# Two-block attention: biased cross-attention with MLP, then windowed gated attention

A Trainium2 kernel in raw Bass, and a series of changes to it. Each change is traced through the code, then its result is given.

The kernel handles the batch in groups of two sequences: block 0 does sixteen-head attention in eight units per group and an MLP, and block 1 does windowed attention in eight units and a gated, normalised output. Every piece of work is a step with an engine, a named semaphore and a list of tokens, and pieces are emitted in the order of a fractional place. order() keeps one list per engine and name in creation order, models each step with LENGTH and picks the next head that can start, the lowest place first. Steps on the tensor engine write eight PSUM banks, and a bank returns when its reading step gives it back. Weights pass through staging areas that later serve as the softmax buffers soft and softT and the MLP's hid, and free lists carry the tokens that guard each reuse.

## The inputs

The reference program's inputs, by name, type and shape:

~~~text
x: float32 [64, 128, 256]
ctx_1024: float32 [64, 128, 256]
L0_xattn_ln_q_g: float32 [256]
L0_xattn_ln_q_b: float32 [256]
L0_xattn_ln_k_g: float32 [256]
L0_xattn_ln_k_b: float32 [256]
L0_xattn_ln_v_g: float32 [256]
L0_xattn_ln_v_b: float32 [256]
L0_xattn_Wq: float32 [16, 64, 256]
L0_xattn_Wk: float32 [16, 64, 256]
L0_xattn_Wv: float32 [16, 64, 256]
L0_xattn_fc_w: float32 [256, 1024]
L0_xattn_fc_b: float32 [256]
L0_xattn_rel_bias: float32 [1023]
L0_xattn_ln2_g: float32 [256]
L0_xattn_ln2_b: float32 [256]
L0_xattn_W1: float32 [1024, 256]
L0_xattn_b1: float32 [1024]
L0_xattn_W2: float32 [256, 1024]
L0_xattn_b2: float32 [256]
L1_xattn_Wq: float32 [256, 256]
L1_xattn_bq: float32 [256]
L1_xattn_Wk: float32 [256, 16]
L1_xattn_bk: float32 [16]
L1_xattn_Wv: float32 [256, 16]
L1_xattn_bv: float32 [16]
L1_xattn_Wo: float32 [256, 256]
L1_xattn_bo: float32 [256]
L1_xattn_Wg: float32 [512, 256]
L1_xattn_bg: float32 [256]
L1_xattn_rms_w: float32 [256]
~~~

## The kernel

This version passes the check below. Parts that the changes do not touch are left out, as marked.

~~~python
from contextlib import ExitStack
import numpy as np
import concourse.bass as bass
from concourse import mybir
F32 = mybir.dt.float32
F32R = mybir.dt.float32r
ALU = mybir.AluOpType
ACT = mybir.ActivationFunctionType
P = 128
HI, LO = 0, 1
BANKS, BANK = 8, 512
class Bank:
    tile, giver = None, None
    def __getitem__(self, key):
        return self.tile[key]
    def give(self, token):
        self.giver = token
class Step:
    def __init__(self, engine, name, value, by, work, after, place):
        self.engine, self.name, self.value, self.by, self.work = engine, name, value, by, work
        self.after, self.place = after, place
class Steps:
    ENGINES = ("sync", "tensor", "vector", "scalar", "gpsimd")
    TABLE = {"gelu": "gelu", "exps0": "exp", "exps1": "exp", "tanh": "exp"}
    LENGTH = dict(
        x_turned=0.43, c_turned=0.43, rawc_turned=0.43, h_turned=0.43, x2_turned=0.43, proj_qk=1.31, proj_v=1.31,
        proj_kv1=1.2, proj_q1=1.75, scores=1.0, scores1=0.45, probs0_turned=0.43, probs1_turned=0.43, pv=1.0,
        pv1=1.0, fc=1.35, w1=1.35, w2=1.45, out_mm=2.6, center=0.43,
score_max0=0.85, score_max1=0.85, neg_max0=0.08, neg_max1=0.08, sum_inv0=0.1, sum_inv1=0.1, k_out=0.8, v_out=0.6, probs0_out_v=0.6, probs1_out_v=0.6, o_lo=0.6, x_lo=0.6, c_lo=0.6, h_lo=0.6,
        hid_hi=0.6, hid_lo=1.15, o1_out=0.33, k1_out=0.25, ag=0.6, gate=0.15, x_hat=0.4, x1=0.6, x2=0.6,
        ln0_stats=0.6, ln2_stats=0.3, x_norm=0.33, c_norm=0.33, h_norm=0.33, kblock_lo=1.05, q1_lo=1.6,
        exps0=1.7, exps1=1.7, q_out=0.72, probs0_out_s=0.48, probs1_out_s=0.48, o_hi=0.48, x_hi=0.48, c_hi=0.48, h_hi=0.48, hid_out=0.72, gelu=2.25,
        q1_out=1.43, x2_out=0.48, rawc_copy=0.48, tanh=0.31, square=0.4, y_out=0.26,
        norm_a0=1.0, norm_a1=1.0, kblock=1.0, vpad=0.33, mix=0.69, rrms=0.46, ln0_rstd=0.96, ln2_rstd=0.63,
        x_plus_fcb=1.23, x1_plus_b2=1.23, raw0=5.0, raw1=5.0, raw2=5.0, raw3=5.0, raw4=5.0, consts=14.0, cols_in=2.2, bias_mm=3.3, folded=0.85, wo_wg=0.85, bcol_made=0.2, bias=0.1, filled=1.6, selected=1.0,
        w_hi=1.0, w_lo=1.2, load_x0=2.5, load_x1=2.5, load_c=2.5, store=2.5)
    TABLE_LOAD = 1.3
    HANDOVER = 0.15
    PATIENCE = 0.0
    ISSUE = 0.1
    def __init__(self, nc, ctx, tiles):
        self.nc, self.ctx, self.tiles = nc, ctx, tiles
        self.sem, self.count, self.engine_of = {}, {}, {}
        self.steps = []
        self.queue = {e: [] for e in self.ENGINES}
        self.place = 0.0
    def step(self, engine, name, work, after=(), by=1):
        if name not in self.sem:
            self.sem[name] = self.ctx.enter_context(self.nc.semaphore(name))
            self.count[name], self.engine_of[name] = 0, engine
        assert self.engine_of[name] == engine
        self.count[name] += by
        after = [token for token in after if token is not None]
        self.steps.append(Step(engine, name, self.count[name], by, work, after, self.place))
        return name, self.count[name]
    def order(self):
        ends, clock, table = {}, dict.fromkeys(self.ENGINES, 0.0), None
        lines = {e: {} for e in self.ENGINES}
        for s in self.steps:
            lines[s.engine].setdefault(s.name, []).append(s)
# ... lines 61 to 65 left out
        def ready(s):
            at = 0.0
            for token in s.after:
# ... lines 69 to 73 left out
                elif token in ends:
                    at = max(at, ends[token] + self.HANDOVER)
                else:
                    return None
            return at
        left = len(self.steps)
        while left:
            pick = None
            for e in self.ENGINES:
# ... lines 83 to 86 left out
                start = max(clock[e], min(at for at, _ in heads))
                at, s = min(((at, s) for at, s in heads if at <= start + self.PATIENCE), key=lambda h: h[1].place)
                if pick is None or start < pick[0]:
                    pick = start, max(start, at), s
# ... lines 91 to 98 left out
            ends[token] = start + length
            clock[s.engine] = start + (self.ISSUE if s.engine == "sync" else length)
            waits = []
            for t in s.after:
# ... lines 103 to 114 left out
    def load(self, name, work, after=()):
        return self.step("sync", name, work, after, by=16)
# ... lines 117 to 124 left out
def two_block_xattn(nc, t):
    NBATCH, SEQ, D = t["x"].shape
    GROUP = 2
    NG = NBATCH // GROUP
    KD = D // P
    TOK = GROUP * SEQ
    F = t["wq_t"].shape[1]
    H0 = 16
    HS = F // H0
    NC_F = F // P
    QUAD = BANK // SEQ
    NQ = H0 // QUAD
    QC = QUAD * HS // P
    QW = QUAD * HS
    H1 = 16
    HD = D // H1
    HPC = P // HD
    NU1 = H1 // QUAD
    WINDOW_HALF = 64
    EPS0, EPS1 = 1e-5, 1e-6
    SCALE0, SCALE1 = float(HS) ** -0.5, float(HD) ** -0.5
    MASKED = -1e30
    LOWEST = -3.0e38
    assert SEQ == P and D == 256
    with ExitStack() as ctx:
        S = Steps(nc, ctx, [ctx.enter_context(nc.psum_tensor(f"bank{i}", [P, BANK], F32)) for i in range(BANKS)])
        step, load = S.step, S.load
        def sb(name, shape, dt=F32):
            return ctx.enter_context(nc.sbuf_tensor(name, shape, dt))
# ... lines 154 to 163 left out
        NORMS = 4
# ... lines 165 to 184 left out
        X = sb("X", [P, 2, GROUP, D])
        C = sb("C", [P, GROUP, D])
        NT = 4
# ... lines 188 to 200 left out
        V = sb("V", [P, 2, GROUP, QW])
        OT = sb("OT", [P, 2, GROUP, QC, SEQ], F32R)
        NS = 4
# ... lines 204 to 210 left out
        HH = NC_F // 2
# ... lines 212 to 214 left out
        UW = QUAD * HD
# ... lines 216 to 221 left out
        VSTEP = UW + HD
# ... lines 223 to 227 left out
        Y = sb("Y", [P, D])
        sumsq = sb("sumsq", [P, 1])
        rrms = sb("rrms", [P, 1])
        def f32(ap):
            return ap.bitcast(F32)
        def mm3(pe, out, stat, mov, first, last, **kw):
            pe.matmul(out, stat(LO), mov(HI), start=first, stop=False, **kw)
            pe.matmul(out, stat(HI), mov(LO), start=False, stop=False, **kw)
            return pe.matmul(out, stat(HI), mov(HI), start=False, stop=last, **kw)
        LOADS, SETUP = -90.0, -80.0
        S.place = -100.0
        cols_in = load("cols_in", lambda sp: sp.dma_start(cols[:], t["cols"]))
        def by_chunk(ap):
            return ap.rearrange("(k p) n -> p k n", p=P)
        consts = None
        for dst, src in ((relb[:], t["rel"]), (rows[:], t["rows"].partition_broadcast(P)),
                         (wkv1[:], by_chunk(t["wkv1"])), (wq1[:], by_chunk(t["wq1"])),
                         (wog[:, :, 0:D], by_chunk(t["wo"])), (wgx[:], by_chunk(t["wg"][D:2 * D, :]))):
            S.place = LOADS + 1.0
            consts = load("consts", lambda sp, dst=dst, src=src: sp.dma_start(dst, src))
        S.place = SETUP
        def pool_consts(pool):
# ... lines 250 to 255 left out
            return pool.memset(vpad[:], 0.0)
        filled = step("gpsimd", "filled", pool_consts)
        def pool_select(pool):
            pool.affine_select(out=ident[:], in_=ident[:], compare_op=ALU.not_equal, fill=1.0, base=0,
# ... lines 260 to 264 left out
            return pool.affine_select(out=block_of[:], in_=block_of[:], compare_op=ALU.is_ge, fill=0.0, base=0,
                                      pattern=[[-HD, HPC]], channel_multiplier=1)
        selected = step("gpsimd", "selected", pool_select, [filled])
        def pool_select2(pool):
            pool.affine_select(out=winb[:], in_=winb[:], compare_op=ALU.is_ge, fill=MASKED,
                               base=WINDOW_HALF, pattern=[[-1, SEQ]], channel_multiplier=1)
            return pool.affine_select(out=block_of[:], in_=block_of[:], compare_op=ALU.is_ge, fill=0.0,
                                      base=HD - 1, pattern=[[HD, HPC]], channel_multiplier=-1)
        masks = step("gpsimd", "selected", pool_select2, [selected])
        heads_made = step("gpsimd", "selected", lambda p: p.tensor_tensor(
            head_of[:], block_of[:, 0:QUAD], block_of[:, QUAD:2 * QUAD], ALU.add), [masks])
        stage = [buf.rearrange("p i n -> p (i n)") for buf in (
# ... lines 277 to 280 left out
        stage_free, stage_used = [None] * 5, [None] * 5
        bias_done, split = {}, {}
        def prepare(name, slot, src, dst, gain=None, shift=None, out_bank=None, n=0):
            buf = stage[slot]
            use, S.place = S.place, LOADS
            raw = load(f"raw{slot}", lambda sp: sp.dma_start(
                buf if len(src.shape) == 2 else buf.rearrange("p (c n) -> p c n", c=src.shape[1]), src),
                [stage_free[slot], stage_used[slot]])
            used, S.place = None, use
            if gain is None:
                hi = step("scalar", "w_hi", lambda a: a.copy(dst(HI), buf), [raw])
                lo = step("vector", "w_lo", lambda v: v.tensor_tensor(
                    dst(LO), buf, f32(dst(HI)), ALU.subtract), [raw, hi])
            else:
                def bias_mm(pe):
                    for c in range(NC_F):
                        last = pe.matmul(out_bank[:, c:c + 1], buf[:, c * P:(c + 1) * P], shift,
                                         start=(n == 0 and c == 0), stop=(n == KD - 1), skip_group_check=True)
                    return last
                used = bias_done[name] = step("tensor", "bias_mm", bias_mm, [raw, cols_in, out_bank])
                hi = step("scalar", "w_hi", lambda a: a.activation(
                    dst(HI), buf, ACT.Identity, scale=gain), [raw, cols_in])
                lo = step("vector", "w_lo", lambda v: v.scalar_tensor_tensor(
                    dst(LO), buf, gain, f32(dst(HI)), ALU.mult, ALU.subtract), [raw, cols_in, hi])
            stage_free[slot], stage_used[slot] = lo, used
            split[name] = lo
        def from_norm(name, i, w, src, bias, slots):
            bank = Bank()
            for n in range(KD):
                prepare(name, slots[n], t[src][n * P:(n + 1) * P, :], lambda part, n=n: w[:, part, n, :],
                        gains[i][:, n:n + 1], shifts[i][:, n:n + 1], bank, n)
            if name == "w1":
                made = step("vector", "bias", lambda v: v.tensor_tensor(
                    bias[:], bank[:, 0:NC_F], bias[:], ALU.add), [bias_done[name], cols_in])
            else:
                made = step("vector", "bias", lambda v: v.tensor_copy(bias[:], bank[:, 0:NC_F]), [bias_done[name]])
            bank.give(made)
            bias_done[name] = made
        def plain(name, w, src, slots):
            half = NC_F // 2
            for n in range(2):
                prepare(name, slots[n], t[src][n * half * P:(n + 1) * half * P, :].rearrange("(c p) n -> p c n", p=P),
                        lambda part, n=n: w[:, part, n * half:(n + 1) * half, :].rearrange("p c n -> p (c n)"))
        from_norm("wq", 0, wq, "wq_t", bq, (SOFT0, SOFTT0))
        from_norm("wk", 1, wk, "wk_t", bk, (HID, SOFTT1))
        from_norm("wv", 2, wv, "wv_t", bv, (SOFT1, SOFT0))
        LOADS, S.place = LOADS + 2.0, 0.5
        plain("wfc", wfc, "fc_t", (SOFTT0, HID))
        S.place = 6.0
        from_norm("w1", 3, w1, "w1_t", b1, (SOFTT1, SOFT1))
        plain("w2", w2, "w2_t", (HID, SOFTT1))
        S.place = 4.0
        bcol = x1[:, 0, :, 0:P]
        bank = Bank()
        token = None
        col_read = [None, None]
        for c in range(NC_F):
            made = step("vector", "bcol_made", lambda v, c=c: v.tensor_scalar(
                bcol[:, c % 2, :], ones[:], bv[:, c:c + 1], None, ALU.mult),
                [filled, bias_done["wv"], col_read[c % 2]])
            def fold(pe, c=c, bank=bank):
                pe.matmul(bank[:, 0:D], bcol[:, c % 2, :], f32(wfc[:, HI, c, :]), start=(c == 0), stop=False)
                return pe.matmul(bank[:, 0:D], bcol[:, c % 2, :], f32(wfc[:, LO, c, :]), start=False,
                                 stop=(c == NC_F - 1))
            col_read[c % 2] = token = step("tensor", "folded", fold, [made, split["wfc"], bank])
        fcb_ready = step("vector", "bias", lambda v, bank=bank: v.tensor_tensor(
            fcb[:], bank[:, 0:D], fcb[:], ALU.add), [token, consts])
        bank.give(fcb_ready)
        S.place = 7.0
        wo_t, wga = stage[SOFT1][:, 0:KD * D], stage[SOFT1][:, KD * D:2 * KD * D]
        got = [load(f"raw{SOFT1}", lambda sp, dst=dst, src=src: sp.dma_start(
            dst.rearrange("p (k n) -> p k n", k=KD), by_chunk(src)), [stage_free[SOFT1], stage_used[SOFT1]])
            for dst, src in ((wo_t, t["wo_t"]), (wga, t["wg"][0:D, :]))][-1:]
        for i in range(KD):
            bank = Bank()
            def wo_wg(pe, i=i, bank=bank):
                for k in range(KD):
                    last = pe.matmul(bank[:, 0:D], wo_t[:, k * D + i * P:k * D + (i + 1) * P],
                                     wga[:, k * D:(k + 1) * D], start=(k == 0), stop=(k == KD - 1))
                return last
            token = step("tensor", "wo_wg", wo_wg, got + [bank])
            done = step("vector", "bias", lambda v, i=i, bank=bank: v.tensor_copy(
                wog[:, i, D:2 * D], bank[:, 0:D]), [token])
            bank.give(done)
        bank = Bank()
        for k in range(KD):
            made = step("vector", "bcol_made", lambda v, k=k: v.tensor_scalar(
                bcol[:, k % 2, :], ones[:], bo_col[:, k:k + 1], None, ALU.mult), [col_read[k % 2], consts])
            token = step("tensor", "folded", lambda pe, k=k, bank=bank: pe.matmul(
                bank[:, 0:D], bcol[:, k % 2, :], wga[:, k * D:(k + 1) * D], start=(k == 0), stop=(k == KD - 1)),
                [made, bank] + got)
        ready = step("vector", "bias", lambda v, bank=bank: v.tensor_tensor(
            bog[:, D:2 * D], bank[:, 0:D], bog[:, D:2 * D], ALU.add), [token, consts])
        wog_ready = done
        bank.give(ready)
        stage_free[SOFT1], stage_used[SOFT1] = token, None
        done = {}
        def of(stage, *index):
            return None if index[0] < 0 else done[stage, index]
        scratch_free = [None] * NT
        scratch_at = [0]
        soft_free = [[stage_free[i], stage_used[i]] for i in (SOFT0, SOFT0, SOFT1, SOFT1)]
        softT_free = [[stage_free[i], stage_used[i]] for i in (SOFTT0, SOFTT0, SOFTT1, SOFTT1)]
        def layernorm_stats(tag, sources, st, mo, rs, after):
            n = len(sources)
            def bn(v):
                for i, src in enumerate(sources):
                    last = v.bn_stats(st[:, i, :], src)
                return last
            a = step("vector", f"{tag}_stats", bn, after)
            def aggregate(v):
                for i in range(n):
                    last = v.bn_aggr(mo[:, i, :], st[:, i, :])
                return last
# ... lines 395 to 397 left out
            return step("gpsimd", f"{tag}_rstd", lambda p: p.tensor_tensor(
                rs[:, 0:n], rs[:, 0:n], half_exp[:, 0:n], ALU.pow), [a, filled])
        def normalise(tag, src, mo, rs, i, after):
            slot = scratch_at[0] % NT
            scratch_at[0] += 1
            token = step("vector", f"{tag}_norm", lambda v: v.tensor_scalar(
                normed[:, slot, :], src, mo[:, i, 0:1], rs[:, i:i + 1], ALU.subtract, ALU.mult),
                list(after) + [scratch_free[slot]])
            return slot, token
        def to_feature_major(tag, pieces, after):
            bank = Bank()
            def transposes(pe):
                for b, src in enumerate(pieces):
                    for k in range(KD):
                        col = k * TOK + b * SEQ
                        last = pe.transpose(bank[:, col:col + SEQ], src[:, k * P:(k + 1) * P], ident[:])
                return last
            return bank, step("tensor", f"{tag}_turned", transposes, list(after) + [bank, selected])
        def split_out(tag, bank, dst, token, free):
            hi = step("scalar", f"{tag}_hi", lambda a: a.copy(dst(HI), bank[:]), [token] + list(free))
            lo = step("vector", f"{tag}_lo", lambda v: v.tensor_tensor(
                dst(LO), bank[:], f32(dst(HI)), ALU.subtract), [token, hi] + list(free))
            bank.give(lo)
            return lo
        def fetch(g):
            s = g % 2
            done["x", (g,)] = load(f"load_x{s}", lambda sp: sp.dma_start(
                X[:, s, :, :], t["x"][g * GROUP:(g + 1) * GROUP].rearrange("b t d -> t b d")), [of("x1", g - 2)])
            done["c", (g,)] = load("load_c", lambda sp: sp.dma_start(
                C[:], t["ctx"][g * GROUP:(g + 1) * GROUP].rearrange("b t d -> t b d")),
                [of("c_norm", g - 1), of("rawc_turned", g - 1)])
        def front_stats(g):
            s = g % 2
            done["ln", (g,)] = layernorm_stats(
                "ln0", [X[:, s, b, :] for b in range(GROUP)] + [C[:, b, :] for b in range(GROUP)],
                stats, moments, rstd, [of("x", g), of("c", g), of("x_norm", g - 1), of("c_norm", g - 1)])
        def front_norm(g, which):
            name = "xc"[which]
            pieces, tokens = [], []
            for b in range(GROUP):
                src = X[:, g % 2, b, :] if which == 0 else C[:, b, :]
                slot, token = normalise(name, src, moments, rstd, which * GROUP + b, [of("ln", g)])
                pieces.append(slot)
                tokens.append(token)
            done[name + "_norm", (g,)] = tokens[-1]
            state[name, g] = pieces
        def front_turn(g, which):
            name, dst = "xc"[which], (xT, cT)[which]
            pieces = state.pop((name, g))
            bank, turned = to_feature_major(name, [normed[:, s, :] for s in pieces], [of(name + "_norm", g)])
            for s in pieces:
                scratch_free[s] = turned
            readers = [of("proj_qk", g - 1, NQ - 1)] + ([of("proj_v", g - 1, NQ - 1)] if which else [])
            lo = split_out(name, bank, lambda part: dst[:, part, :, :].rearrange("p k n -> p (k n)"), turned, readers)
            done[name + "T", (g,)] = lo
        def turn_raw(g):
            bank, turned = to_feature_major("rawc", [C[:, b, :] for b in range(GROUP)], [of("c", g)])
            done["rawc_turned", (g,)] = turned
            done["raw", (g,)] = step("scalar", "rawc_copy", lambda a: a.copy(
                rawcT[:].rearrange("p k n -> p (k n)"), bank[:]),
                                     [turned, of("proj_kv1", g - 1)])
            bank.give(done["raw", (g,)])
# ... lines 460 to 477 left out
        def proj_qk(g, Q):
            s = Q % 2
            for w, src, dst, bias, name in ((wq, xT, qT, bq, "q"), (wk, cT, kT, bk, "k")):
                bank = Bank()
                def mms(pe, w=w, src=src, bank=bank):
                    for c in range(QC):
                        cols = slice((Q * QC + c) * P, (Q * QC + c + 1) * P)
# ... lines 485 to 491 left out
                    def out(a, bank=bank):
                        for c in range(QC):
                            i = Q * QC + c
                            last = a.activation(qT[:, s, c, :], bank[:, c * TOK:(c + 1) * TOK], ACT.Identity,
                                                bias=bq[:, i:i + 1])
                        return last
                    token = step("scalar", "q_out", out, [mm, free, bias_done["wq"]])
                else:
                    def out(v, bank=bank):
                        for c in range(QC):
                            i = Q * QC + c
                            last = v.tensor_scalar(kT[:, s, c, :], bank[:, c * TOK:(c + 1) * TOK], bk[:, i:i + 1],
                                                   None, ALU.add)
                        return last
# ... lines 506 to 509 left out
        def prev_quad(g, Q):
            n = g * NQ + Q - 2
            return n // NQ, n % NQ
        def last_unit(g, Q):
            return g, 2 * Q + 1
# ... lines 515 to 517 left out
            def mms(pe):
                for b in range(GROUP):
                    for k in range(KD):
                        last = mm3(pe, bank[:, b * QW:(b + 1) * QW], lambda part: cT[:, part, k, b * SEQ:(b + 1) * SEQ],
                                   lambda part: wv[:, part, k, Q * QW:(Q + 1) * QW], k == 0, k == KD - 1)
                return last
# ... lines 524 to 527 left out
        def biased_max(bank, bias_tile, scale, scored, slot):
            def add_max(v):
                for h in range(QUAD):
                    last = v.tensor_tensor_reduce(soft[:, slot, h, :], bank[:, h * SEQ:(h + 1) * SEQ], bias_tile[:],
                                                  1.0, LOWEST, ALU.add, ALU.max, row_max[:, slot, h:h + 1])
                return last
            m = step("vector", f"score_max{slot // 2}", add_max, [scored, *soft_free[slot], consts, masks])
            bank.give(m)
            return step("vector", f"neg_max{slot // 2}", lambda v: v.tensor_scalar(
                neg_max[:, slot, :], row_max[:, slot, :], -scale, None, ALU.mult), [m])
        def exponentials(key):
            slot, scale, m = state[key]
            def exps(a):
                for h in range(QUAD):
                    last = a.activation(soft[:, slot, h, :], soft[:, slot, h, :], ACT.Exp,
                                        bias=neg_max[:, slot, h:h + 1], scale=scale,
                                        accum_out=row_sum[:, slot, h:h + 1])
                return last
            state[key] = (slot, step("scalar", "exps" + key[0][1], exps, [m]))
        def divide(key):
            slot, e = state[key]
            r = step("vector", "sum_inv" + key[0][1], lambda v: v.reciprocal(inv_sum[:, slot, :], row_sum[:, slot, :]), [e])
            state[key] = (slot, step("gpsimd", "norm_" + key[0], lambda p: p.tensor_tensor(
                soft[:, slot, :, :], soft[:, slot, :, :],
                inv_sum[:, slot, :].unsqueeze(2).broadcast_to([P, QUAD, SEQ]), ALU.mult), [e, r]))
        def turn_probs(block, slot, normed_token, on_scalar):
            bank = Bank()
            def transposes(pe):
                for h in range(QUAD):
                    last = pe.transpose(bank[:, h * SEQ:(h + 1) * SEQ], soft[:, slot, h, :], ident[:])
                return last
# ... lines 559 to 568 left out
        def tiles(m):
            return m // 2, m % 2 * HS, [(c, b) for c in range(QC) for b in range(GROUP)]
# ... lines 571 to 574 left out
            def mms(pe):
                for h, (c, b) in enumerate(which):
                    last = pe.matmul(bank[:, h * SEQ:(h + 1) * SEQ], qT[r:r + HS, s, c, b * SEQ:(b + 1) * SEQ],
                                     kT[r:r + HS, s, c, b * SEQ:(b + 1) * SEQ], start=True, stop=True)
                return last
# ... lines 580 to 582 left out
        def turn0(g, m):
            slot, token = state["a0", g, m]
            state["a0", g, m] = (slot, turn_probs(0, slot, token, m % 2 == 0))
# ... lines 586 to 602 left out
        def fc(g, Q):
# ... lines 604 to 607 left out
            def mms(pe):
                for b in range(GROUP):
                    for c in range(QC):
                        last = mm3(pe, bank[:, b * D:(b + 1) * D], lambda part: OT[:, part, b, c, :],
                                   lambda part: wfc[:, part, Q * QC + c, :], Q == 0 and b == 0 and c == 0,
                                   Q == NQ - 1 and c == QC - 1, skip_group_check=True)
                return last
# ... lines 615 to 635 left out
        def turn_h(g):
            pieces, tokens = state.pop(("h", g))
            bank, turned = to_feature_major("h", [normed[:, s, :] for s in pieces], tokens)
            for s in pieces:
                scratch_free[s] = turned
            lo = split_out("h", bank, lambda part: hT[:, part, :, :].rearrange("p k n -> p (k n)"), turned, [of("w1", g - 1, 1)])
            done["hT", (g,)] = lo
        def mlp_in(g, half, pair):
            bank = Bank()
            first = half * HH + pair * 2
            def mms(pe):
# ... lines 647 to 651 left out
                return last
            mm = done["w1", (g, half)] = step("tensor", "w1", mms, [of("hT", g), bank, split["w1"]])
            def out(a):
                for c in range(2):
                    last = a.activation(hid[:, pair * 2 + c, :], bank[:, c * TOK:(c + 1) * TOK], ACT.Identity,
                                        bias=b1[:, first + c:first + c + 1])
                return last
            token = step("scalar", "hid_out", out, [mm, state.get("hid_read", stage_free[HID]), bias_done["w1"]])
# ... lines 660 to 671 left out
        def mlp_out(g, half, b):
# ... lines 673 to 675 left out
            def mms(pe):
                for c in range(HH):
                    last = mm3(pe, bank[:, b * D:(b + 1) * D], lambda part: hidS[:, part, c, b * SEQ:(b + 1) * SEQ],
                               lambda part: w2[:, part, half * HH + c, :], half == 0 and b == 0 and c == 0,
                               half == 1 and c == HH - 1, skip_group_check=True)
                return last
            state["w2_read"] = step("tensor", "w2", mms, [state["hidS"], bank, split["w2"]])
        def block1_in(g):
            bank = state["w2"]
            flat = x1[:, g % 2, :, :].rearrange("p b d -> p (b d)")
            x2 = done["x2", (g,)] = step("vector", "x2", lambda v: v.tensor_tensor(flat, bank[:], flat, ALU.add),
                                         [state["w2_read"], of("x1b", g)])
            bank.give(x2)
        def turn_x2(g):
            bank, turned = to_feature_major("x2", [x1[:, g % 2, b, :] for b in range(GROUP)], [of("x2", g)])
            token = done["x2T", (g,)] = step("scalar", "x2_out", lambda a: a.copy(
                x2T[:].rearrange("p k n -> p (k n)"), bank[:]),
                                             [turned, of("out_mm", g - 1, GROUP - 1)])
            bank.give(token)
        def proj_q1(g):
            bank = Bank()
            def mms(pe):
                for c in range(KD):
                    for k in range(KD):
                        last = pe.matmul(bank[:, c * TOK:(c + 1) * TOK], wq1[:, k, c * P:(c + 1) * P], x2T[:, k, :],
                                         start=(k == 0), stop=(k == KD - 1))
                return last
            mm = step("tensor", "proj_q1", mms, [of("x2T", g), bank, consts])
            halves = [(u, u // 2, slice(u % 2 * UW, u % 2 * UW + UW), slice((1 - u % 2) * UW, (2 - u % 2) * UW))
                      for u in range(NU1)]
            free = of("scores1", g - 1, GROUP - 1, NU1 - 1)
            def hi(a):
                for u, c, rows, _ in halves:
                    last = a.activation(qS[rows, u, :], bank[rows, c * TOK:(c + 1) * TOK], ACT.Identity,
                                        bias=bq1[rows, c:c + 1])
                return last
            high = step("scalar", "q1_out", hi, [mm, free])
            def lo(v):
                for u, c, rows, other in halves:
                    last = v.scalar_tensor_tensor(qS[other, u, :], bank[rows, c * TOK:(c + 1) * TOK],
                                                  bq1[rows, c:c + 1], f32(qS[rows, u, :]), ALU.add, ALU.subtract)
                return last
            token = done["q1", (g,)] = step("vector", "q1_lo", lo, [mm, high, free])
            bank.give(token)
        def before(g, b):
            return (g, b - 1) if b else (g - 1, GROUP - 1)
        def spread_k(g, b):
            keys = k1T[:, g % NK1, b * SEQ:(b + 1) * SEQ]
            hi = step("gpsimd", "kblock", lambda p: p.tensor_tensor(
                kblock[:, HI, :, :], keys.unsqueeze(1).broadcast_to([P, QUAD, SEQ]),
                head_of[:].unsqueeze(2).broadcast_to([P, QUAD, SEQ]), ALU.mult),
                [of("v1", g), of("scores1", *before(g, b), NU1 - 1), heads_made])
            def low(v):
                for h in range(QUAD):
                    last = v.scalar_tensor_tensor(kblock[:, LO, h, :], keys, head_of[:, h:h + 1],
                                                  f32(kblock[:, HI, h, :]), ALU.mult, ALU.subtract)
                return last
            done["kblock", (g, b)] = step("vector", "kblock_lo", low, [hi])
        def spread_v(g, b):
            done["vpad", (g, b)] = step("gpsimd", "vpad", lambda p: p.tensor_copy(
                vpad[:].rearrange("p (j n) -> p j n", n=VSTEP)[:, :, 0:HD],
                v1[:, g % NK1, b, :].unsqueeze(1).broadcast_to([P, QUAD, HD])),
                [of("v1", g), of("pv1", *before(g, b), KD - 1), filled])
        def scores1(g, b, u):
            bank = Bank()
            rows, cols = slice(u % 2 * UW, u % 2 * UW + UW), slice(b * SEQ, (b + 1) * SEQ)
            def mms(pe):
                pe.matmul(bank[:], qS[rows, u, cols], kblock[rows, LO, :, :], start=True, stop=False)
                return pe.matmul(bank[:], qS[:, u, cols], kblock[:, HI, :, :], start=False, stop=True)
            mm = done["scores1", (g, b, u)] = step("tensor", "scores1", mms, [of("q1", g), of("kblock", g, b), bank])
            slot = (2 + u) % NS if g == NG - 1 else 2 + u % 2
            state["a1", g, b, u] = (slot, SCALE1, biased_max(bank, winb, SCALE1, mm, slot))
        def turn1(g, b, u):
            slot, token = state["a1", g, b, u]
            state["a1", g, b, u] = (slot, turn_probs(1, slot, token, u % 2 == 1))
        def pv1(g, b, c):
            if c == 0:
                state["o1"] = Bank()
            bank = state["o1"]
            units = [(slot, token, i * UW) for i, (slot, token) in
                     enumerate(state.pop(("a1", g, b, 2 * c + i)) for i in range(2))]
            def mms(pe):
                for h in range(QUAD):
                    for slot, _, r in units:
                        last = pe.matmul(bank[r:r + UW, c * SEQ:(c + 1) * SEQ], vpad[:, h * UW:(h + 1) * UW],
                                         softT[:, slot, h, :], start=(h == 0), stop=(h == QUAD - 1))
                return last
            mm = done["pv1", (g, b, c)] = step("tensor", "pv1", mms,
                                               [units[0][1], units[1][1], of("vpad", g, b), bank])
            for slot, _, _ in units:
                softT_free[slot] = [mm]
            if c == KD - 1:
# ... lines 768 to 771 left out
        def out_mm(g, b):
            bank = Bank()
            def mms(pe):
                pe.matmul(bank[:], o1T[:, 0, :], wog[:, 0, :], start=True, stop=False)
                for k in range(KD):
                    pe.matmul(bank[:, D:2 * D], x2T[:, k, b * SEQ:(b + 1) * SEQ], wgx[:, k, :],
                              start=False, stop=False, skip_group_check=True)
                return pe.matmul(bank[:], o1T[:, 1, :], wog[:, 1, :], start=False, stop=True)
            mm = done["out_mm", (g, b)] = step("tensor", "out_mm", mms, [of("o1", g, b), of("x2T", g), bank, wog_ready, consts])
            pg, pb = before(g, b)
            a0 = step("vector", "ag", lambda v: v.tensor_tensor(ag[:], bank[:], bog[:], ALU.add),
# ... lines 783 to 794 left out
            if b == GROUP - 1:
                done["x1_read", (g,)] = m2
            sq = step("scalar", "square", lambda a: a.activation(gate[:], mixed[:], ACT.Square,
                                                                 accum_out=sumsq[:, 0:1]), [m2])
            done["mix1", (g, b)] = sq
            ms = step("vector", "gate", lambda v: v.tensor_scalar(
                rrms[:], sumsq[:], 1.0 / D, EPS1, ALU.mult, ALU.add), [sq, of("mix_read", pg, pb)])
            rr = step("gpsimd", "rrms", lambda p: p.tensor_tensor(rrms[:], rrms[:], half_exp[:, 0:1], ALU.pow), [ms])
            xh = step("vector", "x_hat", lambda v: v.scalar_tensor_tensor(
                mixed[:], mixed[:], rrms[:, 0:1], rmsw[:], ALU.mult, ALU.mult), [rr, sq, m2])
            state["xhat", g, b] = xh
        def center_out(g, b):
            xh = state.pop(("xhat", g, b))
            bank = Bank()
            mm = done["mix_read", (g, b)] = step("tensor", "center", lambda pe: pe.matmul(
                bank[:, 0:D], center[:], mixed[:], start=True, stop=True), [xh, bank, selected])
            n = g * GROUP + b
            y = step("scalar", "y_out", lambda a: a.copy(Y[:], bank[:, 0:D]), [mm, of("stored", n - 1)])
            bank.give(y)
            done["stored", (n,)] = load("store", lambda sp: sp.dma_start(t["out"][n], Y[:]), [y])
        UNITS = NQ * 2
        MLP_SPAN, BLOCK1_SPAN = 2.3, 8.6
        work = []
        def spread(start, span, pieces):
            work.extend((start + i * span / len(pieces), piece) for i, piece in enumerate(pieces))
        def attention_pieces(n):
            g, m = n // UNITS, n % UNITS
            unit = lambda n: (n // UNITS, n % UNITS)
            running = n < NG * UNITS
            pieces = []
            if running:
                pieces.append(lambda: scores(g, m))
            k = n - 3
            if k >= 1 and k % 2 == 1 and k < NG * UNITS:
                kg, kq = k // UNITS, (k % UNITS) // 2
                pieces.append(lambda: fc(kg, kq))
                if kq == NQ - 1:
                    pieces.append(lambda: finish_attention(kg))
            if running and m == 1:
                pieces.append(lambda: turn_raw(g))
            if running and m == 2:
                pieces.append(lambda: proj_kv1(g))
            if running:
                pieces.append(lambda: exponentials(("a0", g, m)))
            if g + 1 < NG:
                if m == 3:
                    pieces.append(lambda: fetch(g + 1))
                if m == 4:
                    pieces.append(lambda: front_stats(g + 1))
                if m == 5:
                    pieces.append(lambda: (front_norm(g + 1, 0), front_norm(g + 1, 1)))
                if m == UNITS - 2:
                    pieces += [lambda: front_turn(g + 1, 0), lambda: front_turn(g + 1, 1)]
            gq, q = (g, m // 2 + 1) if m // 2 + 1 < NQ else (g + 1, 0)
            if gq < NG and (m % 2 == 0 if gq == g else m == UNITS - 1):
                pieces.append(lambda: proj_qk(gq, q))
            if k >= 0 and k % 2 == 0 and k < NG * UNITS:
                pieces.append(lambda: pv0(k // UNITS, (k % UNITS) // 2))
            if gq < NG and m % 2 == 1:
                pieces.append(lambda: proj_v(gq, q))
            if running:
                pieces.append(lambda: divide(("a0", g, m)))
            if 1 <= n and n - 1 < NG * UNITS:
                pieces.append(lambda: turn0(*unit(n - 1)))
            return pieces
        def mlp_pieces(g):
            into = lambda half, pair: lambda: mlp_in(g, half, pair)
            act = lambda half: lambda: gelu(g, half)
            out = lambda half, b: lambda: mlp_out(g, half, b)
            return [lambda: turn_h(g), into(0, 0), into(0, 1), act(0), into(1, 0), out(0, 0), out(0, 1),
                    into(1, 1), act(1), out(1, 0), out(1, 1), lambda: block1_in(g)]
        def block1_pieces(g):
            pieces = [lambda: (spread_k(g, 0), spread_v(g, 0)), lambda: turn_x2(g), lambda: proj_q1(g)]
            units = [(b, u) for b in range(GROUP) for u in range(NU1)]
            for n in range(len(units) + 4):
                if n < len(units):
                    b, u = units[n]
                    pieces.append(lambda b=b, u=u: (scores1(g, b, u), exponentials(("a1", g, b, u)),
                                                    divide(("a1", g, b, u))))
                    if u == NU1 - 1 and b + 1 < GROUP:
                        pieces.append(lambda b=b: spread_k(g, b + 1))
                if n % 2 == 1 and 0 <= n - 3 < len(units):
                    b, u = units[n - 3]
                    pieces.append(lambda b=b, u=u: pv1(g, b, u // 2))
                    if u // 2 == KD - 1 and b + 1 < GROUP:
                        pieces.append(lambda b=b: spread_v(g, b + 1))
                if 1 <= n and n - 1 < len(units):
                    b, u = units[n - 1]
                    pieces.append(lambda b=b, u=u: turn1(g, b, u))
                if 4 <= n and units[n - 4][1] == NU1 - 1:
                    b = units[n - 4][0]
                    pieces.append(lambda b=b: (out_mm(g, b), center_out(g, b)))
            return pieces
        work.append((-95.0, lambda: fetch(0)))
        spread(SETUP, 1.0, [lambda: front_stats(0), lambda: front_norm(0, 0),
                           lambda: front_norm(0, 1), lambda: front_turn(0, 0), lambda: front_turn(0, 1),
                           lambda: proj_qk(0, 0), lambda: proj_v(0, 0)])
        for n in range(NG * UNITS + 4):
            spread(n, 1.0, attention_pieces(n))
        for g in range(NG):
            start = (g + 1) * UNITS + 3.35
            spread(start, MLP_SPAN, mlp_pieces(g))
            spread(start + MLP_SPAN, BLOCK1_SPAN, block1_pieces(g))
        for S.place, piece in sorted(work, key=lambda w: w[0]):
            piece()
        S.order()
        name, value = done["stored", (NBATCH - 1,)]
        fin = [(S.sem[name], value)]
        block = ctx.enter_context(nc.Block())
        @block.sync
        def _(eng):
            S.replay("sync", eng)
            for sem, value in fin:
                eng.wait_ge(sem, value)
        @block.tensor
        def _(eng):
            S.replay("tensor", eng)
        @block.vector
        def _(eng):
            S.replay("vector", eng)
        @block.scalar
        def _(eng):
            S.replay("scalar", eng)
        @block.gpsimd
        def _(eng):
            S.replay("gpsimd", eng)
def kernel(x, ctx_1024, **w):
    import concourse.bacc as bacc
    from concourse.bass_utils import run_bass_kernel_spmd
    D = x.shape[2]
    T = x.shape[1]
# ... lines 926 to 928 left out
    def columns(v):
        return v.reshape(-1, P).T
    norms = ("0ln_q", "0ln_k", "0ln_v", "0ln2")
    heads_in_chunk = P // a["1Wk"].shape[1]
    arrays = {
# ... lines 934 to 937 left out
        "cols": np.concatenate([columns(a[n + "_g"]) for n in norms] + [columns(a[n + "_b"]) for n in norms] + [
            columns(a["0b1"]), columns(a["1bq"]), columns(a["1bo"]), columns(np.tile(a["1bk"], heads_in_chunk))], axis=1),
        "rows": np.concatenate([a["0fc_b"], a["0b2"], a["1bo"], a["1bg"], a["1rms_w"], a["1bv"]]),
        "wkv1": np.concatenate([np.tile(a["1Wk"], (1, heads_in_chunk)), a["1Wv"]], axis=1),
        "wq1": a["1Wq"], "wo": a["1Wo"], "wo_t": a["1Wo"].T, "wg": a["1Wg"],
    }
    nc = bacc.Bacc("TRN2", target_bir_lowering=False, num_devices=1)
    ins, tensors = {}, {}
    for name, v in arrays.items():
        v = np.ascontiguousarray(v)
        ins[f"in_{name}"] = v
        tensors[name] = nc.dram_tensor(f"in_{name}", v.shape, mybir.dt.from_np(v.dtype), kind="ExternalInput").ap()
    tensors["out"] = nc.dram_tensor("out_0", x.shape, F32, kind="ExternalOutput").ap()
# ... lines 951 to 954 left out
~~~

## The check

Each version is built for the chip and then run in the instruction-level simulator with its race detector on. The run must end, and the outputs must be finite and agree with the reference within bounds. A version can fail by a data race (a PSUM bank conflict among them), a semaphore race, a deadlock, NaN or inf, wrong values, a read of memory that it has not written, or a refusal by the build. The simulator fills memory that was never written with NaN and refuses most reads of bytes that still belong to an earlier tile.

## Change 1, to the kernel above

~~~diff
--- before.py
+++ after.py
@@ -342,7 +342,7 @@
                 pe.matmul(bank[:, 0:D], bcol[:, c % 2, :], f32(wfc[:, HI, c, :]), start=(c == 0), stop=False)
                 return pe.matmul(bank[:, 0:D], bcol[:, c % 2, :], f32(wfc[:, LO, c, :]), start=False,
                                  stop=(c == NC_F - 1))
-            col_read[c % 2] = token = step("tensor", "folded", fold, [made, split["wfc"], bank])
+            col_read[c % 2] = token = step("tensor", "bias_mm", fold, [made, split["wfc"], bank])
         fcb_ready = step("vector", "bias", lambda v, bank=bank: v.tensor_tensor(
             fcb[:], bank[:, 0:D], fcb[:], ALU.add), [token, consts])
         bank.give(fcb_ready)
@@ -358,7 +358,7 @@
                     last = pe.matmul(bank[:, 0:D], wo_t[:, k * D + i * P:k * D + (i + 1) * P],
                                      wga[:, k * D:(k + 1) * D], start=(k == 0), stop=(k == KD - 1))
                 return last
-            token = step("tensor", "wo_wg", wo_wg, got + [bank])
+            token = step("tensor", "bias_mm", wo_wg, got + [bank])
             done = step("vector", "bias", lambda v, i=i, bank=bank: v.tensor_copy(
                 wog[:, i, D:2 * D], bank[:, 0:D]), [token])
             bank.give(done)
@@ -813,7 +813,7 @@
             bank.give(y)
             done["stored", (n,)] = load("store", lambda sp: sp.dma_start(t["out"][n], Y[:]), [y])
         UNITS = NQ * 2
-        MLP_SPAN, BLOCK1_SPAN = 2.3, 8.6
+        MLP_SPAN, BLOCK1_SPAN = 6.0, 8.0
         work = []
         def spread(start, span, pieces):
             work.extend((start + i * span / len(pieces), piece) for i, piece in enumerate(pieces))
@@ -892,7 +892,7 @@
         for n in range(NG * UNITS + 4):
             spread(n, 1.0, attention_pieces(n))
         for g in range(NG):
-            start = (g + 1) * UNITS + 3.35
+            start = (g + 1) * UNITS + 3.0
             spread(start, MLP_SPAN, mlp_pieces(g))
             spread(start + MLP_SPAN, BLOCK1_SPAN, block1_pieces(g))
         for S.place, piece in sorted(work, key=lambda w: w[0]):
~~~

The change counts the matmuls of fold and wo_wg on the semaphore bias_mm, and it starts the MLP pieces at 3.0 with spans of 6.0 and 8.0. Two things are to be checked: whether the folded token kept in stage_free[SOFT1] orders wo_wg's reads of wo_t before soft overwrites them, and whether all reads of a k1T and v1 slot are emitted before proj_kv1 reuses it.

`stage_free[SOFT1], stage_used[SOFT1] = token, None` hands the second bo_col step to slots 2 and 3 of soft. Its list, `[made, bank] + got`, does not name wo_wg. The write in biased_max also waits on `scored`, a scores1 step. The wo_t load needs only the w_lo and bias_mm steps of w1, which hid_out of group 0 needs too. After hid_out, scores1 is behind four w2 steps, x2, x2_turned, x2_out, proj_q1, q1_out and q1_lo, 12.09 in LENGTH against 5.0 for the load. The eight folds that now stand before wo_wg in the bias_mm list take 26.4 at place 4.0 and, apart from one another and a bank, wait on nothing later than the bias_mm steps of w1. The Trainium skill's TensorE page says that MATMULs complete in program order, so scored covers the reads of wo_t.

proj_kv1(g + 2) is emitted at 8g + 18.375 and proj_kv1(g + 3) at 8g + 26.375. Of block 1's 27 pieces, spread_k(g, 1) falls at 8g + 19.67 and spread_v(g, 1) at 8g + 21.74. The kernel it starts from has spread_v(g, 1) at 8g + 18.75, between the same two calls, so the ring `g % NK1` already spans at least three groups, and every read is emitted before reuse.

Verdict: it passes the check.

Result: the version passed the check.

## Change 2, to the kernel above

~~~diff
--- before.py
+++ after.py
@@ -350,7 +350,7 @@
         wo_t, wga = stage[SOFT1][:, 0:KD * D], stage[SOFT1][:, KD * D:2 * KD * D]
         got = [load(f"raw{SOFT1}", lambda sp, dst=dst, src=src: sp.dma_start(
             dst.rearrange("p (k n) -> p k n", k=KD), by_chunk(src)), [stage_free[SOFT1], stage_used[SOFT1]])
-            for dst, src in ((wo_t, t["wo_t"]), (wga, t["wg"][0:D, :]))][-1:]
+            for dst, src in ((wo_t, t["wo_t"]), (wga, t["wg"][0:D, :]))]
         for i in range(KD):
             bank = Bank()
             def wo_wg(pe, i=i, bank=bank):
@@ -813,7 +813,7 @@
             bank.give(y)
             done["stored", (n,)] = load("store", lambda sp: sp.dma_start(t["out"][n], Y[:]), [y])
         UNITS = NQ * 2
-        MLP_SPAN, BLOCK1_SPAN = 2.3, 8.6
+        MLP_SPAN, BLOCK1_SPAN = 6.0, 8.0
         work = []
         def spread(start, span, pieces):
             work.extend((start + i * span / len(pieces), piece) for i, piece in enumerate(pieces))
~~~

The change passes both load tokens in got, rather than the last alone, to wo_wg and the bo_col matmuls, and it sets the spans to 6.0 and 8.0. Two things are to be checked: whether every wait on raw{SOFT1} names a count that the loads in flight can reach in only one way, and whether every token that of() looks up exists when its piece is emitted.

Four loads count on `raw{SOFT1}`, 16 each: wv with n = 0 reaches 16, w1 with n = 1 reaches 32, wo_t 48 and wga 64. The last two carry the same list, `[stage_free[SOFT1], stage_used[SOFT1]]`, so neither waits for the other and both can be in flight. `got` now holds both tokens, and wo_wg takes `got + [bank]`, so the tensor engine waits for 48 beside 64. The Trainium skill's DMA page says that when two DMAs in flight share a semaphore, the later one's increments can fill the earlier one's count. The wait for 48 therefore does not name the wo_t load. A chip would not be harmed, since the same step also waits for 64, which needs all four loads. The detector judges the wait for 48 by itself.

Block 1 starts at 8g + 17.35. out_mm(g, 1) is emitted at 8g + 25.05 and pv1(g, 1, 1) at 8g + 24.76. Their lookups come from turn_x2(g + 1) at 8g + 25.65 and spread_v(g + 1, 0) at 8g + 25.35, so those tokens exist. The wait for 48 remains a semaphore race.

Verdict: it fails with a semaphore race.

Result: the version failed with a semaphore race.

~~~text
SemaphoreRace: PE (I-800) waits for semaphore $112 raw4 >= 48, which can be met by SP (I-92) (incremented it to 48) and also by SP (I-93) (incremented it to 64): on hardware the wait may pass after either.
~~~

## Change 3, on top of change 1

~~~diff
--- before.py
+++ after.py
@@ -350,7 +350,7 @@
         wo_t, wga = stage[SOFT1][:, 0:KD * D], stage[SOFT1][:, KD * D:2 * KD * D]
         got = [load(f"raw{SOFT1}", lambda sp, dst=dst, src=src: sp.dma_start(
             dst.rearrange("p (k n) -> p k n", k=KD), by_chunk(src)), [stage_free[SOFT1], stage_used[SOFT1]])
-            for dst, src in ((wo_t, t["wo_t"]), (wga, t["wg"][0:D, :]))][-1:]
+            for dst, src in ((wo_t, t["wo_t"]), (wga, t["wg"][0:D, :]))]
         for i in range(KD):
             bank = Bank()
             def wo_wg(pe, i=i, bank=bank):
@@ -358,7 +358,7 @@
                     last = pe.matmul(bank[:, 0:D], wo_t[:, k * D + i * P:k * D + (i + 1) * P],
                                      wga[:, k * D:(k + 1) * D], start=(k == 0), stop=(k == KD - 1))
                 return last
-            token = step("tensor", "bias_mm", wo_wg, got + [bank])
+            token = step("tensor", "wo_wg", wo_wg, got + [bank])
             done = step("vector", "bias", lambda v, i=i, bank=bank: v.tensor_copy(
                 wog[:, i, D:2 * D], bank[:, 0:D]), [token])
             bank.give(done)
@@ -366,7 +366,7 @@
         for k in range(KD):
             made = step("vector", "bcol_made", lambda v, k=k: v.tensor_scalar(
                 bcol[:, k % 2, :], ones[:], bo_col[:, k:k + 1], None, ALU.mult), [col_read[k % 2], consts])
-            token = step("tensor", "folded", lambda pe, k=k, bank=bank: pe.matmul(
+            token = step("tensor", "bias_mm", lambda pe, k=k, bank=bank: pe.matmul(
                 bank[:, 0:D], bcol[:, k % 2, :], wga[:, k * D:(k + 1) * D], start=(k == 0), stop=(k == KD - 1)),
                 [made, bank] + got)
         ready = step("vector", "bias", lambda v, bank=bank: v.tensor_tensor(
@@ -743,7 +743,7 @@
                 pe.matmul(bank[:], qS[rows, u, cols], kblock[rows, LO, :, :], start=True, stop=False)
                 return pe.matmul(bank[:], qS[:, u, cols], kblock[:, HI, :, :], start=False, stop=True)
             mm = done["scores1", (g, b, u)] = step("tensor", "scores1", mms, [of("q1", g), of("kblock", g, b), bank])
-            slot = (2 + u) % NS if g == NG - 1 else 2 + u % 2
+            slot = 2 + u % 2
             state["a1", g, b, u] = (slot, SCALE1, biased_max(bank, winb, SCALE1, mm, slot))
         def turn1(g, b, u):
             slot, token = state["a1", g, b, u]
~~~

The change keeps both load tokens in got, returns wo_wg to its own semaphore, counts the bo_col matmuls on bias_mm, and keeps block 1 in slots 2 and 3. Two things are to be checked: whether waits on raw{SOFT1} use only counts that imply landed data, and whether the bias_mm token in stage_free[SOFT1] also covers wo_wg's reads of wo_t.

`got` is a list of two tokens on `raw{SOFT1}`. Before it, wv with n = 0 and w1 with n = 1 bring that semaphore to 16 and 32, so wo_t's token is 48 and wga's 64. Both loads are released by one list, `[stage_free[SOFT1], stage_used[SOFT1]]`, and no line puts wga behind wo_t. wo_wg takes `got + [bank]` and so waits for 48 while wga's increments may also be arriving. By the Trainium skill's DMA page such increments can complete an earlier DMA's count, so 48 does not mean that wo_t has landed. On a chip the same step's wait for 64 would still hold the matmuls until all loads land; it is the detector's rule that the wait for 48 breaks.

The token in stage_free[SOFT1] is now bias_mm at 18: eight from from_norm, eight folds, two bo_col steps. wo_wg has its own semaphore and is not in that count. The first write of slot 2 also waits on `scored`, from scores1 at place 17.89 on the queue where wo_wg has 7.0, and MATMULs complete in program order. That place holds; the wait for 48 is a semaphore race.

Verdict: it fails with a semaphore race.

Result: the version failed with a semaphore race.

~~~text
SemaphoreRace: PE (I-785) waits for semaphore $112 raw4 >= 48, which can be met by SP (I-92) (incremented it to 48) and also by SP (I-93) (incremented it to 64): on hardware the wait may pass after either.
~~~

## Change 4, to the kernel above

~~~diff
--- before.py
+++ after.py
@@ -36,7 +36,7 @@
         w_hi=1.0, w_lo=1.2, load_x0=2.5, load_x1=2.5, load_c=2.5, store=2.5)
     TABLE_LOAD = 1.3
     HANDOVER = 0.15
-    PATIENCE = 0.0
+    PATIENCE = 0.1
     ISSUE = 0.1
     def __init__(self, nc, ctx, tiles):
         self.nc, self.ctx, self.tiles = nc, ctx, tiles
@@ -743,7 +743,7 @@
                 pe.matmul(bank[:], qS[rows, u, cols], kblock[rows, LO, :, :], start=True, stop=False)
                 return pe.matmul(bank[:], qS[:, u, cols], kblock[:, HI, :, :], start=False, stop=True)
             mm = done["scores1", (g, b, u)] = step("tensor", "scores1", mms, [of("q1", g), of("kblock", g, b), bank])
-            slot = (2 + u) % NS if g == NG - 1 else 2 + u % 2
+            slot = 2 + u % 2
             state["a1", g, b, u] = (slot, SCALE1, biased_max(bank, winb, SCALE1, mm, slot))
         def turn1(g, b, u):
             slot, token = state["a1", g, b, u]
@@ -813,7 +813,7 @@
             bank.give(y)
             done["stored", (n,)] = load("store", lambda sp: sp.dma_start(t["out"][n], Y[:]), [y])
         UNITS = NQ * 2
-        MLP_SPAN, BLOCK1_SPAN = 2.3, 8.6
+        MLP_SPAN, BLOCK1_SPAN = 6.0, 8.0
         work = []
         def spread(start, span, pieces):
             work.extend((start + i * span / len(pieces), piece) for i, piece in enumerate(pieces))
@@ -892,7 +892,7 @@
         for n in range(NG * UNITS + 4):
             spread(n, 1.0, attention_pieces(n))
         for g in range(NG):
-            start = (g + 1) * UNITS + 3.35
+            start = (g + 1) * UNITS + 3.0
             spread(start, MLP_SPAN, mlp_pieces(g))
             spread(start + MLP_SPAN, BLOCK1_SPAN, block1_pieces(g))
         for S.place, piece in sorted(work, key=lambda w: w[0]):
~~~

The change sets PATIENCE to 0.1, keeps block 1 in slots 2 and 3 for every group, and starts the MLP pieces at 3.0 with spans of 6.0 and 8.0. Two things are to be checked: whether soft and softT in a slot are fully read before unit u + 2 rewrites them, and whether the folded token covers wo_wg's reads of wo_t under the new order.

`slot = 2 + u % 2` brings unit u + 2 back to unit u's slot, and the free lists are read when a step is emitted. Counting block1_pieces from 0, turn1 of the first unit is piece 5 and scores1 of the third is 6, where biased_max takes `*soft_free[slot]`. pv1 of the first pair is piece 10 and stores `softT_free[slot] = [mm]` before turn1 of the third unit, piece 11. Every group emits these 27 pieces in one order, groups before the last already use this slot rule, and turn_probs receives no g. The last group therefore meets the same waits, and a wait holds in any order that PATIENCE yields.

stage_free[SOFT1] holds folded at 10, eight folds and two bo_col steps, and none of them waits on wo_wg. The first write of slot 2 also waits on `scored`. wo_wg needs a load of 5.0 after w1 is split and its bias_mm is done, while scores1 still has 12.09 of steps after hid_out. PATIENCE only widens the choice of the lowest place, 7.0 against 17.89. MATMULs complete in program order, so scored implies that wo_t has been read.

Verdict: it passes the check.

Result: the version passed the check.

## Change 5, on top of change 4

~~~diff
--- before.py
+++ after.py
@@ -743,7 +743,7 @@
                 pe.matmul(bank[:], qS[rows, u, cols], kblock[rows, LO, :, :], start=True, stop=False)
                 return pe.matmul(bank[:], qS[:, u, cols], kblock[:, HI, :, :], start=False, stop=True)
             mm = done["scores1", (g, b, u)] = step("tensor", "scores1", mms, [of("q1", g), of("kblock", g, b), bank])
-            slot = 2 + u % 2
+            slot = (2 + u) % NS if g == NG - 1 else 2 + u % 2
             state["a1", g, b, u] = (slot, SCALE1, biased_max(bank, winb, SCALE1, mm, slot))
         def turn1(g, b, u):
             slot, token = state["a1", g, b, u]
~~~

The change lets scores1 rotate through all NS slots in the last group, where it had used slots 2 and 3 alone. Two things are to be checked: whether soft_free and softT_free hold block 0's last readers of slots 0 and 1 when block 1 takes them, and whether score_max0 and neg_max0, now shared by both blocks, leave order() a sequence without deadlock.

In the last group `(2 + u) % NS` with NS = 4 gives slots 2, 3, 0 and 1, so u = 2 is the first block 1 unit in slot 0. Its scores1 is piece 6 of 27, counted from 0, at 8·NG + 10.78. Block 0's last turn0 is emitted at 8·NG + 0.5 and its last pv0 at 8·NG + 1, so the free lists are read after block 0's final use. The data agree: scores1 waits on `of("q1", g)`, which descends through x2, w2 and w1 from the last fc, and fc sums OT over every attention unit of that group. Block 0's reads of slots 0 and 1 are complete by then.

`score_max{slot // 2}` and `neg_max{slot // 2}` put u = 2 and 3 into the lists score_max0 and neg_max0. order() keeps a list in creation order, so all entries of block 0 stand first and the four of block 1 last. Each of those four already descends from block 0's last unit, and no entry of block 0 waits on block 1 of the last group. The shared lists add no edge against the data, so no circle can form through them.

Verdict: it passes the check.

Result: the version passed the check.
